# A change to a kernel

A Trainium2 kernel in raw Bass. Each change is traced through the code before it is run; then its result is given, and at the end why.

## The inputs

From the reference program:

~~~python
kernel_name = 'mk_adaln_d2_jaxref_r8_d89cf4'
~~~

The reference program's inputs, by name, type and shape:

~~~text
L0_attn_x: float32 [8, 256, 128]
L0_attn_wq1: float32 [16, 128, 8]
L0_attn_wk1: float32 [16, 128, 8]
L0_attn_wq2: float32 [16, 128, 8]
L0_attn_wk2: float32 [16, 128, 8]
L0_attn_wv: float32 [16, 128, 8]
L0_attn_ln_gamma: float32 [128]
L0_attn_ln_beta: float32 [128]
L0_attn_lamb: float32 []
L0_ffn_wg: float32 [128, 16]
L0_ffn_bg: float32 [16]
L0_ffn_w1: float32 [16, 128, 32]
L0_ffn_b1: float32 [16, 32]
L0_ffn_w2: float32 [16, 32, 128]
L0_ffn_b2: float32 [16, 128]
L0_ffn_gamma: float32 [128]
L0_ffn_beta: float32 [128]
L0_c: float32 [8, 128]
L0_wmod: float32 [128, 768]
L1_attn_Wq: float32 [128, 128]
L1_attn_Wk: float32 [128, 128]
L1_attn_Wv: float32 [128, 128]
L1_attn_Wo: float32 [128, 128]
L1_attn_W_down_kv: float32 [128, 32]
L1_attn_W_up_k: float32 [32, 128]
L1_attn_W_up_v: float32 [32, 128]
L1_ffn_router_w: float32 [128, 8]
L1_ffn_router_b: float32 [8]
L1_ffn_sw1: float32 [128, 256]
L1_ffn_sb1: float32 [256]
L1_ffn_sw2: float32 [256, 128]
L1_ffn_sb2: float32 [128]
L1_ffn_rw1: float32 [8, 128, 256]
L1_ffn_rb1: float32 [8, 256]
L1_ffn_rw2: float32 [8, 256, 128]
L1_ffn_rb2: float32 [8, 128]
L1_c: float32 [8, 128]
L1_wmod: float32 [128, 768]
~~~

## The kernel

This version passes the check below. Parts that the changes do not touch are left out, as marked.

~~~python
import concourse.bass as bass
from concourse import mybir
from contextlib import ExitStack
F32 = mybir.dt.float32
F32R = mybir.dt.float32r
BF16 = mybir.dt.bfloat16
ALU = mybir.AluOpType
ACT = mybir.ActivationFunctionType
AX = mybir.AxisListType
B, T, C, H, HS = 8, 256, 128, 16, 8
NT = T // 128
G, J = 4, 4
E0, F0 = 16, 32
E1, F1 = 8, 256
NF0 = E0 * F0 // 128
NF1 = F1 // 128 + E1 * F1 // 128
EPS = 1e-5
CLAMP = 10000.0
SCALE0 = float(HS) ** -0.5
# ... lines 20 to 25 stand in the diff
        ("w1b", NF1 * 128), ("b1b", NF1), ("w2b", NF1 * C), ("decay", NT * T)]
ROWS = [("gammas", 4 * C), ("lamb", 1), ("bg", E0), ("rb", E1)]
def spans(parts):
    at, out = 0, {}
    for name, n in parts:
        out[name] = (at, at + n)
# ... lines 32 to 36 left out
def ds(i, n=1):
    return bass.ds(i, n)
def build(nc, x, early, late, rows, b2, wup, rb2, out):
    ctx = ExitStack()
    with ctx:
        scope = [ctx]
        def sb(name, shape, dt=F32):
            return scope[0].enter_context(nc.sbuf_tensor(name, shape, dt))
# ... lines 45 to 68 left out
        h2t = sb("h2t", [128, B * T])
# ... lines 70 to 96 left out
        spare = sb("spare", [128, 64])
        vs = sb("vs", [128, NT, H, HS])
        v32 = sb("v32", [128, NT, H, 32])
        wup_s = sb("wup_s", [32, 2 * C])
        rb2_s = sb("rb2_s", [E1 + 1, C])
        wkv = sb("wkv", [128, C])
# ... lines 103 to 108 stand in the diff
        stats = [sb(f"stats{i}", [128, NT, 6]) for i in range(3)]
        meanvar = [sb(f"meanvar{i}", [128, NT, 2]) for i in range(3)]
        rstd = [sb(f"rstd{i}", [128, NT]) for i in range(3)]
        xn1 = sb("xn1", [128, NT, C])
        ht = sb("ht", [128, T])
        hl = sb("hl", [128, 4, 2, T], F32R)
        negmax = sb("negmax", [128, G, 2, NT, J])
        mhl = sb("mhl", [128, G, 2 * NT, J, 2], F32R)
        mrow = sb("mrow", [8, G, 512], F32R)
        ot = sb("ot", [128, 2, 2 * T])
        ok = sb("ok", [128, G, 2, NT, J, HS + 1])
        rs = sb("rs", [128, G, 2, NT * J])
        prod = sb("prod", [128, G, 2, NT, J * HS])
# ... lines 122 to 138 left out
        s_st = [sem(f"stack_loaded{g}") for g in range(G)]
        s_mrow = [sem(f"max_rows_loaded{g}") for g in range(G)]
# ... lines 141 to 154 left out
        s_h2 = sem("h2_ready")
# ... lines 156 to 170 left out
        h2c = sb("h2c", [128, 2, T])
# ... lines 172 to 184 left out
        s_ge = sem("gelu_done")
        s_gs = sem("routing_gpsimd")
        s_mask = sem("mask_done")
        s_hm = sem("hidden_masked")
        s_z = sem("z_done")
        s_zst, s_zmv, s_zeps, s_zrs, s_zn = (sem(f"z_{n}") for n in ("stats", "meanvar", "eps", "rstd", "normal"))
# ... lines 191 to 210 stand in the diff
        o1t = sb("o1t", [128, T])
        yg = sb("yg", [128, NT, C])
        c_w = sem("weights_folded")
        c_wp = sem("weights_products")
        c_s, c_clip, c_mul, c_max = sem("scores1"), sem("clipped"), sem("decayed"), sem("max1")
        c_exp, c_pt, c_ev = sem("exp1"), sem("exp_turned"), sem("exp_turned_copied")
# ... lines 217 to 222 left out
        c_st = [sem(f"stack1_loaded{g}") for g in range(G)]
# ... lines 224 to 251 left out
        ORDER_M = [
            [("mT3", -1, s_mcp, 4, 3), ("mT0", 0, s_mcp, 4, 0), ("xT", 1, s_ht, 1, 0), ("mT1", 0, s_mcp, 4, 1),
             ("q", 1, s_qlo, 1, 0), ("mT2", 0, s_mcp, 4, 2), ("v", 1, s_vs, 1, 0)],
            [("oT1", -1, s_ok, 4, 1), ("oT2", -1, s_ok, 4, 2), ("h2T", -2, s_h2, 1, 0), ("oT3", -1, s_ok, 4, 3),
             ("k", 1, s_klo, 1, 0), ("oT0", 0, s_ok, 4, 0)]]
        def wait_emptied(pe, bank, name, b, orders=ORDER_M):
            order = orders[bank]
            at = [u[0] for u in order].index(name)
            for back in range(1, 2 * len(order)):
                k, it = (at - back) % len(order), b + (at - back) // len(order)
                _, off, s, per, which = order[k]
                if isinstance(it, int) and not 0 <= it + off < B:
                    continue
                pe.wait_ge(s, per * (it + off) + which + 1)
# ... lines 266 to 273 stand in the diff
            for b in range(1, 1 + past):
                body(b)
            with eng.Fori(1 + past, B - 1) as b:
                body(b)
            for b in range(B - 1, B + past):
# ... lines 279 to 288 stand in the diff
            if not isinstance(value, int) or value >= least:
                eng.wait_ge(s, value)
        def b_round(b, u):
            return (b - 1, -1, u + 4) if u < 4 else (b, 0, u - 4)
        def pv_round(b, u):
            return (b - 1, -1, u + 3) if u < 5 else (b, 0, u - 5)
        held = [0]
        def hold(eng):
            k = held[0] = held[0] + 1
            if eng is nc.vector:
                eng.memset(spare[:, k:k + 1], 0.0)
            else:
                eng.tensor_tensor(spare[:, k:k + 1], half[:, 0:1], half[:, 0:1], ALU.mult)
        block = ctx.enter_context(nc.Block())
        @block.sync
        def _(sp):
            sp.dma_start(w_early[:, :], early).then_inc(s_in, 16)
            sp.dma_start(x_all[:, :, :], x).then_inc(s_xin, 16)
            sp.dma_start(w_rows[:, :], rows).then_inc(s_rows, 16)
            sp.dma_start(w_late[:, :], late).then_inc(s_late, 16)
            for b in range(B):
                sp.dma_start(b2t[E0 * b:E0 * b + E0, :], b2).then_inc(s_b2, 16)
            sp.dma_start(wup_s[:, :], wup).then_inc(s_small, 16)
            sp.dma_start(rb2_s[:, :], rb2).then_inc(s_small, 16)
            sp.wait_ge(s_const, 4)
            for g in range(G):
                sp.dma_start(stack[3::16, g, 1, :, :].bitcast(F32),
                             ones[0:8, :].rearrange("p (w t) -> p w t", w=2)).then_inc(s_st[g], 16)
            def load_stack(b, g):
                if g == 0:
                    sp.wait_ge(s_klo, b + 1)
                    sp.wait_ge(s_qlo, b + 1)
                ge(sp, s_b_full, 32 * b - 24 + 8 * g)
                rows_g = slice(32 * g, 32 * g + 32)
                for part, src in ((0, hl[rows_g, 2:0:-1]), (1, hl[rows_g, 2:4]), (2, hl[rows_g, 0:2])):
                    sp.dma_start(stack[part::4, g, :, :, :].bitcast(F32), src.bitcast(F32)).then_inc(s_st[g], 16)
                sp.dma_start(stack[3::16, g, 0, :, :].bitcast(F32),
                             zeros[:, :].rearrange("p (w t) -> p w t", w=2)).then_inc(s_st[g], 16)
            def load_max(b, g):
                sp.wait_ge(s_mcp, 4 * b + g + 1)
                sp.dma_start(stack[3::16, g, 0, :, :].bitcast(F32),
                             mrow[:, g, :].rearrange("p (w t) -> p w t", w=2).bitcast(F32)).then_inc(s_mrow[g], 16)
            def body(b):
                if has(b, -1):
                    load_max(b - 1, 3)
                if has(b, 0):
                    load_stack(b, 2)
                    load_max(b, 0)
                    load_stack(b, 3)
                    load_max(b, 1)
                if has(b, 1):
                    load_stack(b + 1, 0)
                if has(b, 0):
                    load_max(b, 2)
                if has(b, 1):
                    load_stack(b + 1, 1)
            run_loop(sp, body, past=2)
            def load_stack1(b, g):
                if g == 0:
                    sp.wait_ge(c_lo, b + 1)
                ge(sp, c_s, 16 * b - 12 + 4 * g)
                rows_g = slice(32 * g, 32 * g + 32)
                for part, src in ((0, hl1[rows_g, 2:0:-1]), (1, hl1[rows_g, 2:4]), (2, hl1[rows_g, 0:2]),
                                  (3, hl1[rows_g, 0:4:3])):
                    sp.dma_start(stack1[part::4, g, :, :].bitcast(F32), src.bitcast(F32)).then_inc(c_st[g], 16)
            def body1(b):
                if has(b, 0):
                    load_stack1(b, 3)
                if has(b, 1):
                    for g in range(3):
                        load_stack1(b + 1, g)
            run_loop(sp, body1, past=2)
            with sp.Fori(0, B) as b:
                sp.wait_ge(f_acc, ACC_STEPS * NT * (b + 2))
                sp.dma_start(out[:, ds(NT * b, NT), :], x_all[:, ds(NT * b, NT), :]).then_inc(f_out, 16)
            sp.wait_ge(f_out, 16 * B)
        @block.gpsimd
        def _(gp):
            gp.memset(zeros[:, :], 0.0).then_inc(s_const, 1)
            gp.memset(ones[:, :], 1.0).then_inc(s_const, 1)
# ... lines 369 to 392 left out
            def body(b):
                if has(b, 1):
                    inverse_std(0, b + 1)
                if has(b, 0):
                    spread_v(b, 0)
                if has(b, -2):
                    inverse_std(2, b - 2)
                if has(b, 0):
                    spread_v(b, 1)
                if has(b, -1):
                    c = b - 1
                    gp.wait_ge(s_rc, 2 * c + 2)
                    ge(gp, s_o, c)
                    gp.tensor_tensor(prod[:, :, :, :, :].rearrange("p g w t (j d) -> p (g w t j) d", d=HS),
                                     ok[:, :, :, :, :, 0:HS].rearrange("p g w t j d -> p (g w t j) d"),
                                     rs[:, :, :, :].rearrange("p g w x -> p (g w x)").unsqueeze(2).broadcast_to(
                                         [128, G * 2 * NT * J, HS]), ALU.mult).then_inc(s_pr, 1)
                    gp.wait_ge(s_pr, c + 1)
                    ge(gp, s_ln[1][4], c)
                    gp.tensor_tensor(o_t[:, :, :].rearrange("p t (g x) -> p g t x", g=G), prod[:, :, 0, :, :],
                                     prod[:, :, 1, :, :], ALU.subtract).then_inc(s_o, 1)
                    inverse_std(1, c)
                    normalise(1, c, on, o_t)
                    gp.wait_ge(s_ln[1][4], c + 1)
                    if isinstance(c, int) and c == 0:
                        gp.wait_ge(s_tabs, 16)
                    gp.tensor_tensor(og[:, :, :], on[:, :, :], tabs[:, ds(c), 0, :].broadcast_to([128, NT, C]),
                                     ALU.mult).then_inc(s_og, 1)
                    gp.wait_ge(s_og, c + 1)
                    gp.tensor_tensor(ob[:, :, :], og[:, :, :], tabs[:, ds(c), 1, :].broadcast_to([128, NT, C]),
                                     ALU.add).then_inc(s_ob, 1)
                    gp.wait_ge(s_ob, c + 1)
                    gp.tensor_tensor(x_all[:, ds(NT * c, NT), :], x_all[:, ds(NT * c, NT), :], ob[:, :, :],
                                     ALU.add).then_inc(s_xc, 1)
# ... lines 427 to 429 left out
            def rows_in():
# ... lines 431 to 433 left out
                             ).then_inc(s_tabs, 16)
                gp.wait_ge(s_late, 16)
                gp.wait_ge(s_b2, 16 * B)
                for b in range(B):
                    ins = gp.tensor_scalar(b2m[:, b, :], b2t[:, :], wl("blocks", b, 1), None, ALU.mult)
# ... lines 439 to 449 stand in the diff
                gp.tensor_tensor(zrs[:, i, :], zrs[:, i, :], half[:, :], ALU.pow).then_inc(s_zrs, 1)
                gp.wait_ge(s_zn, b + 3)
                gp.tensor_tensor(zg[:, i, :, :], zn[:, i, :, :], tabs[:, ds(b), 2, :].broadcast_to([128, NT, C]),
                                 ALU.mult).then_inc(s_zg, 1)
                gp.wait_ge(s_zg, b + 1)
                gp.tensor_tensor(zb[:, i, :, :], zg[:, i, :, :], tabs[:, ds(b), 3, :].broadcast_to([128, NT, C]),
                                 ALU.add).then_inc(s_zb, 1)
# ... lines 457 to 465 stand in the diff
                gp.wait_ge(c_ln[i][2], b + 1)
                gp.tensor_tensor(rstd1[i][:, :], rstd1[i][:, :], half[:, :], ALU.pow).then_inc(c_ln[i][3], 1)
            def spread_v1(b, part):
                gp.wait_ge(c_vs, b + 1)
                ge(gp, c_pv, 4 * b - 2 + 2 * part)
# ... lines 471 to 473 left out
            def body1(b):
                for u in range(H):
                    if has(b, 0):
                        n = 16 * b + u
                        gp.wait_ge(c_clip, n + 1)
                        ge(gp, c_exp, n - 3)
                        gp.tensor_tensor(dec[:, u % 4, :], clip[:, u % 2, :], wl("decay"), ALU.mult).then_inc(c_mul, 1)
                    if u == 0 and has(b, 1):
                        inverse_std1(0, b + 1)
                    if u == 5 and has(b, 0):
                        spread_v1(b, 0)
                    if u == 7 and has(b, 0):
                        spread_v1(b, 1)
                    if u == 10 and has(b, -1):
                        c = b - 1
                        gp.wait_ge(c_rc, c + 1)
                        ge(gp, c_oT, c)
                        for p in range(2):
                            for w in range(2):
                                g = 2 * p + w
                                ins = gp.tensor_tensor(
                                    o1[:, :, 32 * g:32 * g + 32].rearrange("p t (j d) -> p t j d", d=HS),
                                    ok1[:, p, w, :, :, 0:HS],
                                    rs1[:, p, w, :, :].unsqueeze(3).broadcast_to([128, NT, J, HS]), ALU.mult)
                        ins.then_inc(c_o, 1)
                    if u == 1 and has(b, -2):
                        c = b - 2
                        gp.wait_ge(c_yg, c + 1)
                        gp.tensor_tensor(x_all[:, ds(NT * c, NT), :], x_all[:, ds(NT * c, NT), :], yg[:, :, :],
# ... lines 503 to 510 stand in the diff
            with gp.Fori(1, B // 2) as pair:
                for i in range(2):
                    b = 2 * pair + i
                    gp.wait_ge(f_se, NT * (b - 1))
                    hold(gp)
                    gp.tensor_copy(w9c[:, i, :], w9t[:, ds(T * b, T)]).then_inc(f_wc, 1)
        @block.scalar
        def _(act):
# ... lines 519 to 527 left out
            def copy_pv(b, g):
                act.wait_ge(s_pv, 8 * b + 2 * g + 2)
                ge(act, s_otr, 4 * b + g - 1)
                nc.scalar.activation(ot[:, g % 2, :], ps_pv[g % 2][:, :], ACT.Copy).then_inc(s_ot, 1)
            def copy_turned(b, g):
# ... lines 533 to 536 left out
                nc.scalar.activation(ok[:, g, :, :, :, :].rearrange("p w t j d -> p (w t) j d"), src,
                                     ACT.Copy).then_inc(s_ok, 1)
            def copy_max(b, g):
                act.wait_ge(s_mtr, 4 * b + g + 1)
                ge(act, s_mrow[g], 16 * b)
                nc.scalar.activation(mrow[:, g, :], ps_m[0][0:8, :], ACT.Copy).then_inc(s_mcp, 1)
            def body(b):
                for u in range(8):
                    bb, off, r = b_round(b, u)
                    pb, poff, pr = pv_round(b, u)
                    for j in range(2):
                        if has(b, off):
                            exp_fill(bb, r, j)
                    if u == 0 and has(b, -1):
                        copy_max(b - 1, 3)
                    if u in (2, 4, 6) and has(b, 0):
                        copy_max(b, u // 2 - 1)
                    for j in range(2, 4):
                        if has(b, off):
                            exp_fill(bb, r, j)
                    if pr % 2 and has(b, poff):
                        copy_pv(pb, pr // 2)
                    if u % 2 and has(b, 0 if u == 7 else -1):
                        copy_turned(b if u == 7 else b - 1, (u + 1) // 2 % 4)
                    if u == 4 and has(b, -2):
                        act.wait_ge(s_h2p, b - 1)
                        nc.scalar.activation(h2t[:, ds(T * (b - 2), T)], ps_m[1][:, 0:T], ACT.Identity,
                                             scale=mod_c[:, 3, ds(b - 2)], bias=mod_c[:, 2, ds(b - 2)]).then_inc(s_h2, 1)
                    if u == 3 and has(b, 1):
                        act.wait_ge(s_xt, b + 2)
                        ge(act, s_v, b + 1)
                        nc.scalar.activation(ht[:, :], ps_m[0][:, 0:T], ACT.Identity, scale=mod_c[:, 1, ds(b + 1)],
                                             bias=mod_c[:, 0, ds(b + 1)]).then_inc(s_ht, 1)
                    if u == 5 and has(b, 1):
                        act.wait_ge(s_q, b + 2)
                        for g in range(G):
                            ge(act, s_st[g], 64 * (b + 1) + 16, 17)
                        nc.scalar.activation(hl[:, 2, :, :].rearrange("p w t -> p (w t)"), ps_m[0][:, :],
                                             ACT.Copy).then_inc(s_qhi, 1)
                        act.wait_ge(s_k, b + 2)
                        nc.scalar.activation(hl[:, 1, :, :].rearrange("p w t -> p (w t)"), ps_m[1][:, :],
                                             ACT.Copy).then_inc(s_khi, 1)
                    if u == 6 and has(b, 1):
                        act.wait_ge(s_v, b + 2)
                        ge(act, s_vc, 2 * b + 2)
                        nc.scalar.activation(vs[:, :, :, :].rearrange("p t h d -> p (t h d)"), ps_m[0][:, 0:T],
                                             ACT.Copy).then_inc(s_vs, 1)
            def gelu(n):
                f, c = n % NF0, n // NF0
                act.wait_ge(s_g, n + 1)
                nc.scalar.activation(h1[:, f, c * 512:(c + 1) * 512], ps_b[n % 2][:, :], ACT.Gelu,
                                     bias=wl("b1", f, 1)).then_inc(s_ge, 1)
            def before_last():
# ... lines 590 to 600 stand in the diff
                                     ident.unsqueeze(2).broadcast_to([128, 128, F0]), ACT.Copy).then_inc(s_gs, 1)
# ... lines 602 to 611 stand in the diff
                    if has(b, off):
                        n = 16 * (b + off) + h
                        act.wait_ge(c_max, n + 1)
                        ge(act, c_pt, n - 1)
                        for t in range(NT):
                            ins = nc.scalar.activation(prob1[:, h % 2, t * T:(t + 1) * T], dec[:, h % 4, t * T:(t + 1) * T],
# ... lines 618 to 620 left out
                    if has(b, off):
# ... lines 622 to 625 left out
                        nc.scalar.activation(probt[:, h // 4 % 2, h % 4, :], ps_b[h % 2][:, :],
                                             ACT.Copy).then_inc(c_ev, 1)
                    for p, tick, off in ((0, 14, 0), (1, 6, -1)):
                        if u == tick and has(b, off):
# ... lines 630 to 632 left out
                            nc.scalar.activation(ot1[:, p, :], ps_pv[p][:, :], ACT.Copy).then_inc(c_ot, 1)
                    for p, tick in ((0, 3), (1, 9)):
                        if u == tick and has(b, -1):
# ... lines 636 to 640 left out
                            nc.scalar.activation(ok1[:, p, :, :, :, :].rearrange("p w t j d -> p (w t) j d"), src,
                                                 ACT.Copy).then_inc(c_ok, 1)
                    if u == 10 and has(b, -2):
                        act.wait_ge(c_h4p, b - 1)
                        nc.scalar.activation(h2t[:, ds(T * (b - 2), T)], ps_m[0][:, 0:T], ACT.Identity,
                                             scale=mod_c[:, 7, ds(b - 2)], bias=mod_c[:, 6, ds(b - 2)]).then_inc(c_h4, 1)
                    if u == 5 and has(b, 1):
                        act.wait_ge(c_xt, b + 2)
                        ge(act, c_v, b + 1)
                        nc.scalar.activation(ht1[:, :], ps_m[0][:, 0:T], ACT.Identity, scale=mod_c[:, 5, ds(b + 1)],
                                             bias=mod_c[:, 4, ds(b + 1)]).then_inc(c_ht, 1)
                    if u == 7 and has(b, 1):
                        act.wait_ge(c_qk, b + 2)
                        for g in range(G):
                            ge(act, c_st[g], 64 * (b + 1))
                        nc.scalar.activation(hl1[:, 2, :], ps_m[0][:, 0:T], ACT.Copy).then_inc(c_qhi, 1)
                        nc.scalar.activation(hl1[:, 1, :], ps_m[0][:, T:2 * T], ACT.Copy).then_inc(c_khi, 1)
                    if u == 12 and has(b, 1):
                        act.wait_ge(c_v, b + 2)
                        ge(act, c_vc, 2 * b + 2)
                        nc.scalar.activation(vs[:, :, :, :].rearrange("p t h d -> p (t h d)"), ps_m[0][:, 0:T],
                                             ACT.Copy).then_inc(c_vs, 1)
                    if u == 14 and has(b, -1):
                        act.wait_ge(c_oT, b)
                        ge(act, c_y, b - 1)
                        nc.scalar.activation(o1t[:, :], ps_m[0][:, 0:T], ACT.Copy).then_inc(c_ots, 1)
            def gelus(c, i, f2):
                n = 9 * c + f2
                act.wait_ge(f_h, n + 1)
                for k in range(2):
                    f = 2 * f2 + k
                    ins = nc.scalar.activation(hid[:, i, f, :], ps_b[(i + f2) % 2][:, k * T:(k + 1) * T], ACT.Gelu,
                                               bias=wl("b1b", f, 1))
                ins.then_inc(f_ge, 1)
# ... lines 675 to 681 stand in the diff
                gelus(1, 1, f2)
            for i in range(4):
                act.wait_ge(f_wt, i + 1)
                nc.scalar.activation(w9t[:, 512 * i:512 * (i + 1)], ps_pv[i % 2][0:E1 + 1, :],
                                     ACT.Copy).then_inc(f_wtc, 1)
            with act.Fori(1, B // 2) as pair:
# ... lines 688 to 691 left out
        def _(dve):
# ... lines 693 to 756 left out
            def body(b):
                for u in range(8):
# ... lines 759 to 763 left out
                    if u == 0 and has(b, 1):
                        ge(dve, s_ln[0][4], b + 1)
                        ln_stats(0, b + 1, lambda t: x_all[:, ds(NT * (b + 1) + t), :].rearrange("p a c -> p (a c)"))
                    if u == 2 and has(b, -2):
# ... lines 768 to 770 left out
                        ln_stats(2, c, lambda t: x_all[:, ds(NT * c + t), :].rearrange("p a c -> p (a c)"))
                    if u == 4 and has(b, -2):
# ... lines 773 to 775 left out
                        for t in range(NT):
                            ins = nc.vector.tensor_scalar(xn2[:, t, :].unsqueeze(1), x_all[:, ds(NT * c + t), :],
# ... lines 778 to 780 left out
                    if u == 2 and has(b, 1):
                        dve.wait_ge(s_ln[0][3], b + 2)
                        ge(dve, s_xt, b + 1)
                        for t in range(NT):
                            ins = nc.vector.tensor_scalar(xn1[:, t, :].unsqueeze(1), x_all[:, ds(NT * (b + 1) + t), :],
# ... lines 786 to 811 left out
            run_loop(dve, body, past=2, first=gates, aside=fold)
# ... lines 813 to 857 left out
            step(nc.vector.tensor_scalar(sel[:, :], route[:, :], -1.0, None, ALU.is_equal))
            def mask_hidden(b, i):
                dve.wait_ge(s_mask, b + 1)
                for f in range(0, NF0, 2):
                    ins = nc.vector.tensor_tensor(hm[:, i, f:f + 2, :], h1[:, f:f + 2, ds(T * b, T)],
                                                  [ps_a, ps_b][i][f // 2][:, :].rearrange("p (f t) -> p f t", f=2),
# ... lines 864 to 869 stand in the diff
                ins.then_inc(s_zst, 1)
                dve.wait_ge(s_zst, b + 1)
                hold(dve)
# ... lines 873 to 880 stand in the diff
                                                  zmv[:, i, t, 0:1], zrs[:, i, t:t + 1], ALU.subtract, ALU.mult)
                ins.then_inc(s_zn, 1)
# ... lines 883 to 889 stand in the diff
                                             x_all[:, ds(NT * b + t), :].rearrange("p a c -> p (a c)"))
                ins.then_inc(c_ln[i][0], 1)
                dve.wait_ge(c_ln[i][0], b + 1)
                hold(dve)
                for t in range(NT):
                    ins = nc.vector.bn_aggr(meanvar1[i][:, t, :], stats1[i][:, t, :])
                ins.then_inc(c_ln[i][1], 1)
            def normalise1(i, b, dst):
                dve.wait_ge(c_ln[i][3], b + 1)
                for t in range(NT):
                    ins = nc.vector.tensor_scalar(dst[:, t, :].unsqueeze(1), x_all[:, ds(NT * b + t), :],
                                                  meanvar1[i][:, t, 0:1], rstd1[i][:, t:t + 1], ALU.subtract, ALU.mult)
                ins.then_inc(c_ln[i][4], 1)
            def body1(b):
                for u in range(H):
# ... lines 905 to 910 left out
                    h, off = at(u, 2)
                    if has(b, off):
                        n = 16 * (b + off) + h
                        dve.wait_ge(c_mul, n + 1)
                        ge(dve, c_exp, n - 3)
# ... lines 916 to 921 stand in the diff
                        ge(dve, c_xt, b + 1)
                        normalise1(0, b + 1, xn3)
                    if u == 10 and has(b, -1):
                        dve.wait_ge(c_ok, 2 * b)
                        ge(dve, c_o, b - 1)
# ... lines 927 to 929 left out
                    if u == 8 and has(b, 1):
                        dve.wait_ge(c_khi, b + 2)
                        for lo, hi, part in ((0, 2, 0), (3, 1, 1)):
                            ins = nc.vector.tensor_tensor(hl1[:, lo, :], ps_m[0][:, part * T:(part + 1) * T],
                                                          hl1[:, hi, :].bitcast(F32), ALU.subtract)
                        ins.then_inc(c_lo, 1)
                    if u == 0 and has(b, -2):
                        dve.wait_ge(c_y, b - 1)
                        ge(dve, c_x, b - 2)
                        nc.vector.tensor_tensor(yg[:, :, :], ps_m[1][:, 0:T].rearrange("p (t c) -> p t c", t=NT),
                                                tabs[:, ds(b - 2), 4, :].broadcast_to([128, NT, C]),
                                                ALU.mult).then_inc(c_yg, 1)
                    if u == 3 and has(b, -2):
                        dve.wait_ge(c_x, b - 1)
                        ge(dve, c_ln[1][4], b - 2)
                        ln_stats1(1, b - 2)
# ... lines 946 to 953 stand in the diff
                ins.then_inc(f_r, 1)
                dve.wait_ge(f_r, steps[0])
            over1 = lambda t: t[:, :].unsqueeze(2).broadcast_to([128, B * NT, E1])
            iota1 = wl("iota", 0, E1).unsqueeze(1).broadcast_to([128, B * NT, E1])
            dve.wait_ge(f_lg, 2)
# ... lines 959 to 980 left out
            def token_tile(c, i, t):
                base = ACC_STEPS * (NT * (c + 1) + t)
                k = [0]
                w = lambda e: w9[:, ds(NT * c + t), e]
# ... lines 985 to 988 left out
                def then():
                    dve.wait_ge(f_acc, base + k[0])
# ... lines 991 to 993 left out
                for e in range(1, E1):
                    then()
                    link1(nc.vector.scalar_tensor_tensor(acc[:, t, e % 2, :], expert(e), w(e), acc[:, t, 1 - e % 2, :],
                                                         ALU.mult, ALU.add))
                then()
                link1(nc.vector.tensor_tensor(acc[:, t, 0, :], acc[:, t, 1, :], ps_pv[t][:, 0:C], ALU.add))
                then()
                link1(nc.vector.tensor_tensor(tile(acc[:, t, 1, :]), tile(acc[:, t, 0, :]), tabs[:, ds(c), 5, :], ALU.mult))
                then()
                link1(nc.vector.tensor_tensor(x_all[:, ds(NT * c + t), :], tile(acc[:, t, 1, :]), x_all[:, ds(NT * c + t), :],
# ... lines 1004 to 1010 left out
        def _(pe):
# ... lines 1012 to 1084 left out
            def project(bank, first, s):
                for w in range(2):
                    ins = mm(ps_m[bank][:, w * T:(w + 1) * T], we("wqk0", (first + w) * C, C), ht[:, :],
                             start=True, stop=True)
                ins.then_inc(s, 1)
            def body(b):
                for u in range(8):
                    bb, off, r = b_round(b, u)
                    pb, poff, pr = pv_round(b, u)
                    for j in range(4):
                        if j == 1 and has(b, poff):
                            pv(pb, pr)
                        if j == 3 and u % 2 and has(b, 0 if u == 7 else -1):
                            g = (u + 1) // 2 % 4
                            turn_pv(b if u == 7 else b - 1, g, b)
                        if j == 2:
                            if u == 0 and has(b, -1):
                                turn_max(b - 1, 3, b)
                            if u in (2, 4, 6) and has(b, 0):
                                turn_max(b, u // 2 - 1, b)
                        if has(b, 0):
                            a_fill(b, u, j)
                        if has(b, off):
                            b_fill(bb, r, j)
                    if u == 4 and has(b, -2):
                        wait_emptied(pe, 1, "h2T", b)
                        pe.wait_ge(s_ln[2][4], b - 1)
                        turn(1, xn2, s_h2p)
                    if u == 3 and has(b, 1):
                        wait_emptied(pe, 0, "xT", b)
                        pe.wait_ge(s_ln[0][4], b + 2)
                        turn(0, xn1, s_xt)
                    if u == 5 and has(b, 1):
                        pe.wait_ge(s_ht, b + 2)
                        wait_emptied(pe, 0, "q", b)
                        project(0, 0, s_q)
                        wait_emptied(pe, 1, "k", b)
                        project(1, 2, s_k)
                    if u == 6 and has(b, 1):
                        wait_emptied(pe, 0, "v", b)
                        for t in range(NT):
                            ins = mm(ps_m[0][:, t * C:(t + 1) * C], ht[:, t * 128:(t + 1) * 128], we("wv0"),
                                     start=True, stop=True)
                        ins.then_inc(s_v, 1)
# ... lines 1129 to 1135 left out
            def hidden(n):
# ... lines 1137 to 1142 left out
                pe.wait_ge(s_h2, 2 * c + 2)
                mm(ps_b[n % 2][:, :], wl("w1", f * 128, 128), h2t[:, c * 512:(c + 1) * 512], start=True,
                   stop=True).then_inc(s_g, 1)
            def logits(lo, hi):
                for t in range(lo, hi):
                    o = ps_a[0][:, t * E0:(t + 1) * E0]
                    mm(o, ones[0:1, 0:128], wr("bg"), start=True, stop=False)
                    ins = mm(o, h2t[:, t * 128:(t + 1) * 128], wl("wg"), start=False, stop=True)
                ins.then_inc(s_lg, 1)
            def before_last():
                pe.wait_ge(s_small, 32)
# ... lines 1154 to 1170 stand in the diff
            for t in range(NT):
                ins = nc.tensor.transpose(ps_a[1][:, t * 128:(t + 1) * 128],
                                          rt[:, t, :, :].rearrange("p b e -> p (b e)"), ident)
            ins.then_inc(s_rt, 1)
            pe.wait_ge(s_ge, 16)
            pe.wait_ge(s_gs, 2)
            pe.wait_ge(s_r, 23 + 2 * (T // 16) + 2)
            pe.wait_ge(s_ot, 4 * B)
            def mask(b, i):
                for f in range(NF0):
                    ins = mm([ps_a, ps_b][i][f // 2][:, f % 2 * T:(f % 2 + 1) * T],
                             spread[:, ds((E0 * b + 4 * f) * F0, 128)], selb[:, :], start=True, stop=True)
                ins.then_inc(s_mask, 1)
            def experts0(b, i, last=False):
                if not last:
                    mask(b + 1, 1 - i)
                pe.wait_ge(s_hm, b + 1)
                pe.wait_ge(s_h2c, b + 1)
                pe.wait_ge(s_zn, b + 1)
                for t in range(NT):
                    o = ps_pv[i][:, t * C:(t + 1) * C]
                    for f in range(NF0):
                        mm(o, hm[:, i, f, t * 128:(t + 1) * 128], wl("w2", f * C, C), start=(f == 0), stop=False)
                    mm(o, sel[:, t * 128:(t + 1) * 128], b2m[:, ds(b), :].rearrange("p a c -> p (a c)"),
# ... lines 1195 to 1203 stand in the diff
                    pe.wait_ge(c_st[g], 64 * (b + 1))
                ge(pe, c_clip, n - 1)
                rows_j = slice(32 * j, 32 * j + 32)
                for t in range(NT):
                    ins = mm(ps_a[h % 2][:, t * T:(t + 1) * T], stack1[rows_j, g, 0, t * 128:(t + 1) * 128],
                             stack1[rows_j, g, 1, :], start=True, stop=True)
# ... lines 1210 to 1229 left out
            def body1(b):
                for u in range(H):
# ... lines 1232 to 1239 left out
                    for p, tick, off in ((0, 2, -1), (1, 8, -1)):
                        if u == tick and has(b, off):
                            wait_emptied(pe, 1, f"t{p}", b, ORDER_1)
                            pe.wait_ge(c_ot, 2 * (b + off) + p + 1)
                            for k in range(2 * NT):
                                ins = nc.tensor.transpose(ps_m[1][:, k * 128:(k + 1) * 128],
                                                          ot1[:, p, k * 128:(k + 1) * 128], ident)
                            ins.then_inc(c_otr, 1)
                    if u == 4 and has(b, 1):
                        wait_emptied(pe, 0, "xT", b, ORDER_1)
                        pe.wait_ge(c_ln[0][4], b + 2)
                        turn(0, xn3, c_xt)
                    if u == 6 and has(b, 1):
                        wait_emptied(pe, 0, "qk", b, ORDER_1)
                        pe.wait_ge(c_ht, b + 2)
                        mm(ps_m[0][:, 0:T], wl("wq"), ht1[:, :], start=True, stop=True)
                        mm(ps_m[0][:, T:2 * T], wrec[:, 0:C], ht1[:, :], start=True, stop=True).then_inc(c_qk, 1)
# ... lines 1257 to 1260 left out
                    if u == 11 and has(b, 1):
                        wait_emptied(pe, 0, "v", b, ORDER_1)
                        for t in range(NT):
                            ins = mm(ps_m[0][:, t * C:(t + 1) * C], ht1[:, t * 128:(t + 1) * 128], wrec[:, C:2 * C],
# ... lines 1265 to 1277 left out
            def hidden1(c, i, f2):
                ge(pe, f_ge, 9 * c + f2 - 1)
                for k in range(2):
                    ins = mm(ps_b[(i + f2) % 2][:, k * T:(k + 1) * T], wl("w1b", (2 * f2 + k) * 128, 128),
                             h2t[:, ds(T * c, T)], start=True, stop=True)
                ins.then_inc(f_h, 1)
            def logits1(lo, hi):
                for t in range(lo, hi):
                    o = ps_a[0][:, t * E1:(t + 1) * E1]
                    mm(o, ones[0:1, 0:128], wr("rb"), start=True, stop=False)
                    ins = mm(o, h2t[:, t * 128:(t + 1) * 128], wl("router"), start=False, stop=True)
                ins.then_inc(f_lg, 1)
            def before_last1():
                pe.wait_ge(c_ev, 16 * B)
                pe.wait_ge(c_clip, 16 * B)
                pe.wait_ge(c_h4, B - 1)
# ... lines 1294 to 1300 stand in the diff
                hidden1(1, 1, f2)
            pe.wait_ge(f_r, W9_STEPS)
            pe.wait_ge(c_ot, 2 * B)
            for i in range(4):
                if i >= 2:
# ... lines 1306 to 1322 left out
            def chunk(c, i, last=False, ahead=True):
                for f2 in range(NF1 // 2):
                    if not last and ahead:
# ... lines 1326 to 1334 left out
            chunk(B - 1, 1, last=True)
# ... lines 1336 to 1377 left out
~~~

## The check

Each version is built for the chip and then run in the instruction-level simulator with its race detector on. The run must end, and the outputs must be finite and agree with the reference within bounds. A version can fail by a data race, a semaphore race, a deadlock, NaN or inf, wrong values, a read of memory that it has not written, or a refusal by the build. The simulator fills memory that was never written with NaN and refuses most reads of bytes that still belong to an earlier tile. The race detector takes semaphore waits and drains, with what follows from them, as order. Queue order serves between TensorE's matmuls and transposes, except in the row-tile case below; on another engine it does not order a compute instruction's write after an earlier compute instruction's read, whatever the distance. It also counts as data races, when nothing orders them, two engines on one PSUM bank and 32-partition quadrant, reads included; two matmuls from different row tiles of one tiling mode into one bank and quadrant; and two Pool instructions in which different Q7 cores both read or both write the same 16 partitions, the cores being counted from each operand's start partition. A wait on an engine's compute instruction covers its earlier compute instructions. Most reads of SBUF or PSUM bytes last written under another tensor's name are refused, padding included.

## Change 1, to the kernel above

~~~diff
--- before.py
+++ after.py
@@ -20,6 +20,7 @@
 SCALE1 = 1.0 / (float(C) ** 0.5 + 1e-8)
 ACC_STEPS = E1 + 3
 W9_STEPS = 19
+EARLY_HIDDEN = 6
 EARLY = [("ct", 2 * B), ("wmod0", 6 * C), ("wmod1", 6 * C), ("wqk0", 4 * C), ("wv0", C), ("ident", 128)]
 LATE = [("wg", E0), ("w1", E0 * F0), ("b1", NF0), ("w2", NF0 * C), ("iota", E0), ("blocks", B),
         ("wq", C), ("wkt", C), ("wvt", C), ("wo", C), ("wdown", 32), ("router", E1),
@@ -103,6 +104,13 @@
         wlat = sb("wlat", [32, C])
         wrec = sb("wrec", [128, 2 * C])
         s_small = sem("small_loaded")
+        stack1 = sb("stack1", [128, G, 2, T], F32R)
+        stats1 = [sb(f"stats1_{i}", [128, NT, 6]) for i in range(2)]
+        meanvar1 = [sb(f"meanvar1_{i}", [128, NT, 2]) for i in range(2)]
+        rstd1 = [sb(f"rstd1_{i}", [128, NT]) for i in range(2)]
+        xn3 = sb("xn3", [128, NT, C])
+        ht1 = sb("ht1", [128, T])
+        hl1 = sb("hl1", [128, 4, T], F32R)
         new_scope()
         stack = sb("stack", [128, G, 2, 2, T], F32R)
         probs = sb("probs", [128, 2, J, NT * T])
@@ -191,20 +199,13 @@
         s_h2c = sem("h2_copied")
         s_zg, s_zb, s_zx = sem("z_gamma"), sem("z_beta"), sem("z_added")
         new_scope()
-        stack1 = sb("stack1", [128, G, 2, T], F32R)
         clip = sb("clip", [128, 2, NT * T])
         dec = sb("dec", [128, 4, NT * T])
         prob1 = sb("prob1", [128, 2, NT * T])
         probt = sb("probt", [128, 2, J, NT * T])
-        stats1 = [sb(f"stats1_{i}", [128, NT, 6]) for i in range(2)]
-        meanvar1 = [sb(f"meanvar1_{i}", [128, NT, 2]) for i in range(2)]
-        rstd1 = [sb(f"rstd1_{i}", [128, NT]) for i in range(2)]
-        xn3 = sb("xn3", [128, NT, C])
+        ot1 = sb("ot1", [128, 2, 2 * T])
         xn4 = sb("xn4", [128, NT, C])
-        ht1 = sb("ht1", [128, T])
-        hl1 = sb("hl1", [128, 4, T], F32R)
         negmax1 = sb("negmax1", [128, 4, NT])
-        ot1 = sb("ot1", [128, 2, 2 * T])
         ok1 = sb("ok1", [128, 2, 2, NT, J, HS + 1])
         rs1 = sb("rs1", [128, 2, 2, NT, J])
         o1 = sb("o1", [128, NT, C])
@@ -266,8 +267,10 @@
                 return
         def has(b, off):
             return not isinstance(b, int) or 0 <= b + off < B
-        def run_loop(eng, body, aside=lambda: None, past=1, first=lambda: None, last=lambda: None):
-            body(-1)
+        def run_loop(eng, body, aside=lambda: None, past=1, first=lambda: None, last=lambda: None,
+                     started=False):
+            if not started:
+                body(-1)
             first()
             body(0)
             aside()
@@ -279,10 +282,11 @@
                 if b == B + past - 1:
                     last()
                 body(b)
-        def over_pairs(eng, body):
+        def over_pairs(eng, body, then=lambda: None):
             with eng.Fori(0, B // 2 - 1) as pair:
                 for i in range(2):
                     body(2 * pair + i, i)
+            then()
             body(B - 2, 0)
             body(B - 1, 1, last=True)
         def ge(eng, s, value, least=1):
@@ -439,11 +443,7 @@
                 ins.then_inc(s_gs, 1)
             gp.wait_ge(s_xin, 16)
             run_loop(gp, body, rows_in, past=2, first=rows_out)
-            def turn_back(b, i):
-                gp.tensor_copy(h2c[:, i, :], h2t[:, ds(T * b, T)]).then_inc(s_h2c, 1)
             def experts0(b, i, last=False):
-                if not last:
-                    turn_back(b + 1, 1 - i)
                 gp.wait_ge(s_zmv, b + 1)
                 gp.tensor_tensor(zrs[:, i, :], zmv[:, i, :, 1], eps_c[:, :], ALU.add).then_inc(s_zeps, 1)
                 gp.wait_ge(s_zeps, b + 1)
@@ -457,9 +457,6 @@
                 gp.wait_ge(s_zb, b + 1)
                 gp.tensor_tensor(x_all[:, ds(NT * b, NT), :], x_all[:, ds(NT * b, NT), :], zb[:, i, :, :],
                                  ALU.add).then_inc(s_zx, 1)
-            gp.wait_ge(s_h2, B)
-            turn_back(0, 0)
-            over_pairs(gp, experts0)
             def inverse_std1(i, b):
                 gp.wait_ge(c_ln[i][1], b + 1)
                 gp.tensor_tensor(rstd1[i][:, :], meanvar1[i][:, :, 1], eps_c[:, :], ALU.add).then_inc(c_ln[i][2], 1)
@@ -503,8 +500,8 @@
                                          ALU.add).then_inc(c_x, 1)
                     if u == 4 and has(b, -2):
                         inverse_std1(1, b - 2)
-            gp.wait_ge(s_zx, B)
-            run_loop(gp, body1, past=2)
+            over_pairs(gp, experts0, then=lambda: body1(-1))
+            run_loop(gp, body1, past=2, started=True)
             gp.wait_ge(f_wtc, 4)
             for i in range(2):
                 gp.tensor_copy(w9c[:, i, :], w9t[:, T * i:T * (i + 1)]).then_inc(f_wc, 1)
@@ -590,11 +587,11 @@
                 act.wait_ge(c_wp, 1)
                 nc.scalar.activation(wlat[:, :], ps_a[1][0:32, 0:C], ACT.Copy).then_inc(c_w, 1)
                 act.wait_ge(s_late, 16)
-                for n in range(6):
+                for n in range(3):
                     gelu(n)
                 act.wait_ge(c_wp, 2)
                 nc.scalar.activation(wrec[:, :], ps_a[1][:, C:3 * C], ACT.Copy).then_inc(c_w, 1)
-                for n in range(6, 12):
+                for n in range(3, EARLY_HIDDEN):
                     gelu(n)
             def spreading():
                 nc.scalar.activation(spread[:, :].rearrange("p (r f) -> p r f", f=F0),
@@ -602,10 +599,16 @@
             run_loop(act, body, past=2, first=spreading, last=before_last)
             act.wait_ge(s_r, 2)
             nc.scalar.activation(lg[:, :, :], lg[:, :, :], ACT.Exp).then_inc(s_rexp, 1)
-            for n in range(12, 16):
+            for n in range(EARLY_HIDDEN, 16):
                 gelu(n)
             act.wait_ge(s_rt, 1)
             nc.scalar.activation(route[:, :], ps_a[1][:, 0:T], ACT.Copy).then_inc(s_rtc, 1)
+            def copy_h2(b, i):
+                nc.scalar.activation(h2c[:, i, :], h2t[:, ds(T * b, T)], ACT.Copy).then_inc(s_h2c, 1)
+            def experts0(b, i, last=False):
+                if not last:
+                    act.wait_ge(s_zn, b + 2)
+                    copy_h2(b + 1, 1 - i)
             def body1(b):
                 for u in range(H):
                     h, off = at(u, 3)
@@ -675,7 +678,10 @@
             def before_last1():
                 for f2 in range(NF1 // 2):
                     gelus(0, 0, f2)
-            run_loop(act, body1, past=2, last=before_last1)
+            act.wait_ge(s_h2, B)
+            copy_h2(0, 0)
+            over_pairs(act, experts0, then=lambda: body1(-1))
+            run_loop(act, body1, past=2, started=True, last=before_last1)
             act.wait_ge(f_r, 2)
             nc.scalar.activation(lg1[:, :, :], lg1[:, :, :], ACT.Exp).then_inc(f_exp, 1)
             for f2 in range(NF1 // 2):
@@ -864,6 +870,8 @@
                                                   ALU.mult)
                 ins.then_inc(s_hm, 1)
             def experts0(b, i, last=False):
+                if not last:
+                    mask_hidden(b + 1, 1 - i)
                 dve.wait_ge(s_z, b + 1)
                 for t in range(NT):
                     ins = nc.vector.bn_stats(zst[:, i, t, :], ps_pv[i][:, t * C:(t + 1) * C])
@@ -873,8 +881,6 @@
                 for t in range(NT):
                     ins = nc.vector.bn_aggr(zmv[:, i, t, :], zst[:, i, t, :])
                 ins.then_inc(s_zmv, 1)
-                if not last:
-                    mask_hidden(b + 1, 1 - i)
                 dve.wait_ge(s_zrs, b + 1)
                 for t in range(NT):
                     ins = nc.vector.tensor_scalar(zn[:, i, t, :], ps_pv[i][:, t * C:(t + 1) * C],
@@ -883,7 +889,6 @@
             dve.wait_ge(s_ge, 16)
             nc.vector.memset(spare[:, 0:1], 0.0).then_inc(s_zn, 2)
             mask_hidden(0, 0)
-            over_pairs(dve, experts0)
             def ln_stats1(i, b):
                 for t in range(NT):
                     ins = nc.vector.bn_stats(stats1[i][:, t, :],
@@ -916,6 +921,7 @@
                         nc.vector.tensor_reduce(negmax1[:, h % 4, :], dec[:, h % 4, :].rearrange("p (t k) -> p t k", t=NT),
                                                 AX.X, ALU.max, negate=True).then_inc(c_max, 1)
                     if u == 0 and has(b, 1):
+                        dve.wait_ge(s_zx, b + 2)
                         ge(dve, c_ln[0][4], b + 1)
                         ln_stats1(0, b + 1)
                     if u == 2 and has(b, 1):
@@ -946,8 +952,8 @@
                     if u == 6 and has(b, -2):
                         ge(dve, c_h4p, b - 2)
                         normalise1(1, b - 2, xn4)
-            dve.wait_ge(s_zx, B)
-            run_loop(dve, body1, past=2)
+            over_pairs(dve, experts0, then=lambda: body1(-1))
+            run_loop(dve, body1, past=2, started=True)
             steps[0] = 0
             def step1(ins):
                 steps[0] += 1
@@ -1154,17 +1160,17 @@
                 pe.wait_ge(s_a_max, 32 * B)
                 pe.wait_ge(c_w, 1)
                 mm(ps_a[1][0:32, 0:C], wl("wdown"), wkv[:, :], start=True, stop=True).then_inc(c_wp, 1)
-                for n in range(6):
+                for n in range(3):
                     hidden(n)
                 pe.wait_ge(c_w, 2)
                 mm(ps_a[1][:, C:3 * C], wlat[:, :], wup_s[:, :], start=True, stop=True).then_inc(c_wp, 1)
-                for n in range(6, 12):
+                for n in range(3, EARLY_HIDDEN):
                     hidden(n)
                 logits(0, NT * (B - 2))
             run_loop(pe, body, past=2, first=before_first, last=before_last)
             pe.wait_ge(s_h2, B)
             logits(NT * (B - 2), NT * B)
-            for n in range(12, 16):
+            for n in range(EARLY_HIDDEN, 16):
                 hidden(n)
             pe.wait_ge(c_w, 3)
             pe.wait_ge(s_r, 23)
@@ -1195,9 +1201,6 @@
                        start=False, stop=False)
                     ins = mm(o, h2c[:, i, t * 128:(t + 1) * 128], ident, start=False, stop=True)
                 ins.then_inc(s_z, 1)
-            mask(0, 0)
-            over_pairs(pe, experts0)
-            pe.wait_ge(s_zn, B + 2)
             def scores1(b, h):
                 n, g, j = 16 * b + h, h // 4, h % 4
                 if j == 0:
@@ -1294,7 +1297,10 @@
                 for f2 in range(NF1 // 2):
                     hidden1(0, 0, f2)
                 logits1(0, NT * (B - 1))
-            run_loop(pe, body1, past=2, last=before_last1)
+            mask(0, 0)
+            over_pairs(pe, experts0, then=lambda: body1(-1))
+            pe.wait_ge(s_zn, B + 2)
+            run_loop(pe, body1, past=2, started=True, last=before_last1)
             pe.wait_ge(c_h4, B)
             logits1(NT * (B - 1), NT * B)
             for f2 in range(NF1 // 2):
~~~

### Trace

1. The diff, in order.
 - Constant `EARLY_HIDDEN = 6`.
 - `stack1`, `stats1`, `meanvar1`, `rstd1`, `xn3`, `ht1`, `hl1` leave the scope that holds `clip` and are allocated before the `new_scope()` that precedes `stack`. `ot1` moves ahead of `xn4`.
 - `run_loop` gets `started`, and `over_pairs` gets `then`, called before bodies B-2 and B-1.
 - GpSimd loses `turn_back` and the waits `s_h2 >= B` and `s_zx >= B`.
 - ScalarE gains `copy_h2` and `experts0`, and splits its early gelus 3 and 3.
 - VectorE does `mask_hidden(b + 1, 1 - i)` first. Its `s_zx >= B` becomes `s_zx >= b + 2` inside `body1`.
 - TensorE splits hidden 3, 3 and 10, and runs `body1(-1)` before experts 6 and 7, with `s_zn >= B + 2` after them.

2. Space. The moved tensors take 8192 (`stack1`) + 96 + 32 + 16 + 1024 + 1024 + 4096 = 14480 bytes per partition. The outer part grows by about this and the scope that holds `clip` shrinks by about it. The total cannot be formed because many allocations are left out.

3. Does an engine reach `body1(-1)` twice or never? `over_pairs` loops pair 0..2, so b = 0..5, then calls `then()`, then bodies 6 and 7. `started=True` skips the second call. All four compute engines pass both. SP keeps its plain `run_loop`. The counts are unchanged.

4. Can `body1(-1)` deadlock among the engines?
 - VectorE at b=-1 waits `s_zx >= 1`, given by GpSimd's experts0(0), then raises `c_ln[0][1]`. GpSimd answers in its own `body1(-1)`.
 - VectorE normalises `xn3`. TensorE transposes, ScalarE makes `ht1`, TensorE projects, ScalarE makes `hl1`, and VectorE subtracts and raises `c_lo`.
 - TensorE arrives after experts0(5). VectorE's experts0(5) needs mask(6) and z(5), both issued there. ScalarE's last wait before is `s_zn >= 7`, which is 2 plus zn(0..4).
 - Afterwards z(6) needs `s_h2c >= 7`. The initial copy plus bodies 0..5 give seven. Copy 7 waits `s_zn >= 8`, which zn(5) gives. No cycle is found.

5. Is `h2c` overwritten while it is read? `copy_h2(b + 1, 1 - i)` waits `s_zn >= b + 2`. With the initial 2, that means zn(b-1) is done. VectorE reached zn(b-1) after `s_z >= b`, so z(b-1), the last reader of slot 1-i, has finished. At b=0 the slot has no earlier z reader. For b=6, `s_zn >= 8` covers zn(5) and so z(5). The bytes themselves are free: ScalarE waited on `s_rt`, far behind TensorE's attention. TensorE waits `s_h2c >= b + 1` before reading. Closed.

6. Does the earlier `mask_hidden` break `hm` or the masks' banks? It writes `hm[:, 1-i]`, last read by z(b-1). VectorE's previous body waited `s_z >= b`. It reads banks filled by mask(b+1), which TensorE issues before z(b), and it waits `s_mask >= b + 2`. TensorE's mask(b+2) goes to the other set, after `s_hm >= b + 1`. There is no collision, and no wait on z(b) sits ahead of the mask.

7. Which banks does `body1(-1)` use? In the printed lines: `ps_m[0]` for xT, qk and v. The experts use `ps_a`, `ps_b` and `ps_pv`. The latest old users of `ps_m[0]` were ScalarE copies and VectorE subtractions. TensorE has since waited `s_h2c >= 6` and `s_hm >= 6`, which are later instructions on those engines. `vs` is overwritten by ScalarE after `s_zn >= 7`. Zn(4) followed GpSimd's `s_zrs`, which covers old `vs` readers on GpSimd as well.

8. Do `xn3`, `ht1`, `hl1`, `stats1` or `stack1` share bytes with live expert buffers? They are now outside the reused scopes. Each is written under its own name before it is read. SP's `load_stack1(0, g)` waits `c_lo >= 1`; its `c_s` targets at b=0 are -12, -8 and -4, so it needs nothing more. It may run beside experts 6 and 7, and `stack1` is private.

9. Does `x_all` stay ordered? Body b reads tile b+1 after `s_zx >= b + 2`: 1 at b=-1, 2 at b=0, 8 at b=6, exact each time. GpSimd's later `x_all` plus `yg` update follows `c_yg`. For c=0 that is made at VectorE body 2, after `s_zx >= 3`; for c=7 it follows `s_zx >= 8`. Closed.

10. Does the loss of `s_zx >= B` expose the scope that holds `clip`, whose tensors may lie over the expert buffers?
 - VectorE in body1(0) has waited only for `s_zx >= 1` when `clip` is first written, while GpSimd may still be in zg(7), zb(7), zx(7).
 - At u=2 it waits `c_ln[0][3] >= 2`. GpSimd raises that in body1(0), after zx(7), which covers everything later.
 - `prob1` waits `c_max`, whose reduction follows `c_mul`, again behind zx(7).
 - What remains is `clip` at u=0 and 1 and GpSimd's first `dec`. That lies within bytes 0..4095 and 4096..12287 of the scope that holds `clip`, if a scope starts where the former began.

11. Do `zg`, `zb` or `zn` lie in those first 12 KiB? In the middle scope the lines before and after `h2c` are left out, so this cannot be decided. The printed code shows routing tensors such as `lg`, `rt` and `route`, used before the experts, which may well fill the front. Nothing printed shows the overlap.

12. TensorE's scores into `ps_a` come after `s_zn >= B + 2`, which covers VectorE's mask reads and `ps_pv` reads. The next-phase banks are closed.

13. Hidden split. ScalarE does gelu 0..2, the `wrec` copy, 3..5, then Exp, then 6..15. TensorE does hidden 0..2, the `wrec` product, 3..5, logits, then 6..15. Exp needs `s_r >= 2` from both logits parts, and the second needs only `s_h2 >= B`. Both orders match. Exp no longer waits behind hidden 6..11.

14. Operands. ScalarE copies fp32 SBUF to fp32 SBUF at `ds(T * b, T)`, a form already used for `h2t`. The Trainium skill on SBUF gives ScalarE a read and a write port, so this is legal.

15. Weighing. The handshakes, slots and banks close. The riskiest new access is the first `clip` and `dec` write beside GpSimd's expert 7. The wait on `c_ln[0][3]` closes all but its first two or three ticks, and the rest depends on an unseen layout. The other open point is space. The forecast is a pass, with a data race as the main alternative.

Verdict before the run: it passes the check (chance of passing: 70 in 100).

### Result

The version passed the check.

## Why change 1 passed

A near version read memory that it had not written, or went out of bounds:

~~~text
RuntimeError: Attempt to read data for sbuf tensor hl1 (id: 45) accessed memory that's uninitialized
~~~

From that version to this one:

~~~diff
--- before.py
+++ after.py
@@ -362,5 +362,5 @@
                     for g in range(3):
                         load_stack1(b + 1, g)
-            run_loop(sp, body1, past=2, started=True)
+            run_loop(sp, body1, past=2)
             with sp.Fori(0, B) as b:
                 sp.wait_ge(f_acc, ACC_STEPS * NT * (b + 2))
~~~

The passing version adds a `started` flag that skips `body(-1)`. The compute engines' body1 loops pass it because each runs `body1(-1)` through `then=`. SP has no `over_pairs` call, so its plain `run_loop(sp, body1, past=2)` is the only place where SP's `body1(-1)` runs.

That trip issues `load_stack1(0, 0)`, `(0, 1)` and `(0, 2)`. The `c_lo` wait stands under `if g == 0`, so `load_stack1(0, 0)` alone waits `c_lo >= 1`. The other loads of batch 0 rely on SP having passed that wait.

The near version adds `started=True` on SP. SP's first trip is then `body1(0)`, whose first call is `load_stack1(0, 3)`. With g = 3 there is no `c_lo` wait, and the `c_s` target is 16*0 - 12 + 12 = 0, for which `ge` emits no wait. The DMA therefore reads `hl1[rows_g, 2:0:-1]` before ScalarE has written it. That matches the message naming `hl1`; this load is the only printed reader of `hl1` with no wait on its writers before it. Groups 0 to 2 of batch 0 would also never be loaded, so TensorE's `c_st` count would fall short (not run).

The deciding rule comes from the code: the guard exists only for g = 0. That unwritten memory may as a rule not be read comes from the check's text and the message.

On a chip. No chip run of this version is shown, and a pass in the simulator leaves that open.

The trace in hindsight. Steps 3 and 8 decided it: SP keeps the full loop, and the stack loads follow `c_lo`. Step 8 is false in "SP's `load_stack1(0, g)` waits `c_lo >= 1`": only g = 0 waits. Groups 1 and 2 follow it in SP's order, and so does group 3, whose `c_s` target is 0. The step missed that unguarded group, which the near version exposes.

Step 9's `s_zx >= 3` is a true bound, but VectorE's body 2 itself waits for 4 before making `yg`.

Steps 10 and 11 left the first `clip` and `dec` writes beside expert 7 open on left-out layout, and step 2 left the space total open. The pass settles the writes for the checker only; the space is settled by the build. Step 13 rested on left-out `s_r` lines.

To carry over. When a prologue trip moves out of a shared loop helper, check for each engine that the trip still runs exactly once. Check also which later unguarded accesses rely on a wait that only that trip makes, as here under `if g == 0`.
